# Compressed interaction network over gathered embeddings with a dense top network

A Trainium2 kernel in raw Bass, and a series of changes to it. Each change is traced through the code, then its result is given.

The batch of 512 examples is walked as four turns of four groups, each group holding four tiles of eight examples with 16 embedding values each. The pool engine gathers the embedding rows of the next turn, the tensor engine transposes them and contracts the field pairs into `cur0_ps`, and `contract1` multiplies that result, split into `chi` and `clo`, with the second-layer weights into the four banks of `t_ps`. The scalar and vector engines scale those banks by `xr` into the two halves of `prod`, the vector and pool engines sum them into `cur1`, and `contract_d`, `s_out` and `layer2` carry the sums over the embedding axis to the third layer; a dense network on the collected `z0t`, `z1t` and `z2t` closes the kernel. Each engine runs its own instruction stream, with the next group's first layer interleaved between the current group's tiles. Only counting semaphores, raised as instructions complete, order the engines against each other.

## The inputs

The reference program's inputs, by name, type and shape:

~~~text
dense_ctx: float32 [512, 16]
ids: int32 [512, 39]
tbl_0: float32 [1250, 16]
tbl_1: float32 [1250, 16]
tbl_2: float32 [125000, 16]
tbl_3: float32 [1250, 16]
tbl_4: float32 [1000, 16]
tbl_5: float32 [1000, 16]
tbl_6: float32 [12500, 16]
tbl_7: float32 [1250, 16]
tbl_8: float32 [12500, 16]
tbl_9: float32 [125000, 16]
tbl_10: float32 [125000, 16]
tbl_11: float32 [1250, 16]
tbl_12: float32 [12500, 16]
tbl_13: float32 [1250, 16]
tbl_14: float32 [12500, 16]
tbl_15: float32 [1000, 16]
tbl_16: float32 [12500, 16]
tbl_17: float32 [1250, 16]
tbl_18: float32 [1250, 16]
tbl_19: float32 [12500, 16]
tbl_20: float32 [1250, 16]
tbl_21: float32 [1250, 16]
tbl_22: float32 [1000, 16]
tbl_23: float32 [125000, 16]
tbl_24: float32 [12500, 16]
tbl_25: float32 [1250, 16]
tbl_26: float32 [1250, 16]
tbl_27: float32 [12500, 16]
tbl_28: float32 [1000, 16]
tbl_29: float32 [125000, 16]
tbl_30: float32 [125000, 16]
tbl_31: float32 [125000, 16]
tbl_32: float32 [1000, 16]
tbl_33: float32 [1250, 16]
tbl_34: float32 [125000, 16]
tbl_35: float32 [125000, 16]
tbl_36: float32 [12500, 16]
tbl_37: float32 [12500, 16]
tbl_38: float32 [12500, 16]
W_top1: float32 [400, 512]
b_top1: float32 [512]
W_top2: float32 [512, 256]
b_top2: float32 [256]
W_top3: float32 [256, 1]
L0_rec_f0: float32 [1521, 128]
L0_rec_f1: float32 [4992, 128]
L0_rec_f2: float32 [4992, 128]
~~~

## The kernel

This version passes the check below.

~~~python
from contextlib import ExitStack
import concourse.bass as bass
from concourse import mybir
ALU = mybir.AluOpType
ACT = mybir.ActivationFunctionType
AX = mybir.AxisListType
F32 = mybir.dt.float32
F32R = mybir.dt.float32r
I32 = mybir.dt.int32
U32 = mybir.dt.uint32
P = 128
NF = 39
D = 16
B = 512
H = 128
B8 = P // D
GT = 4
NG = B // (B8 * GT)
TG = P // (B8 * GT)
NTURN = NG // TG
GROWS = GT * P
LO = 64
KX = LO + NF
KREP = 3
NPAIR = KREP * NF
NJ = 7
NK = (NF + 1) // 2
LASTP = (NK - KREP * (NJ - 1)) * NF
FQ = 4
NQ = (NF + FQ - 1) // FQ
ACT_Q = [0, 2, 4, 5, 7, 9]
DVE_Q = [1, 3, 6, 8]
NSLOT = sum(min(FQ, NF - FQ * q) for q in ACT_Q)
HALF = (NSLOT + 1) // 2
NT = 4
F1 = NF + 1
HID1, HID2 = 512, 256
ND = 16
C_ID, C_MASK, C_SEL = 0, P, P + B8
C_SELX = C_SEL + (NJ + 1) * NPAIR
NC_CONST = C_SELX + F1
def fields(q):
    return range(FQ * q, min(FQ * q + FQ, NF))
def build(nc, ids, tables, consts, w0a, w0b, w1, w2, dense_t, wt1, bt1, wt2, bt2, wt3, out):
    with ExitStack() as ctx:
        def sb(name, shape, dt=F32):
            return ctx.enter_context(nc.sbuf_tensor(name, shape, dt))
        def ps(name, shape):
            return ctx.enter_context(nc.psum_tensor(name, shape, F32))
        def sem(name):
            return ctx.enter_context(nc.semaphore(name))
        t_ps = ps("t_ps", [P, NT, 512])
        b_ps = ps("b_ps", [P, 2, 512])
        cur0_ps = ps("cur0_ps", [P, 512])
        misc_ps = ps("misc_ps", [P, 512])
        s_ps = misc_ps[:, 0:F1 * B8]
        xr_ps = misc_ps[:, F1 * B8:F1 * B8 + GT * F1]
        w1hi = sb("w1hi", [P, NF * H], F32R)
        w1lo = sb("w1lo", [P, NF * H], F32R)
        w2_sb = sb("w2_sb", [P, NF, H])
        s_sb = sb("s_sb", [P, F1, P])
        w1_stage = s_sb[:, 0:NF, :].rearrange("p f m -> p (f m)")
        prod = sb("prod", [P, 2, NSLOT, H])
        stage = prod[:, :, :, :].rearrange("p a s m -> p (a s m)")
        c_stage = stage[:, 0:NC_CONST]
        w0a_st = stage[:, NC_CONST:NC_CONST + NJ * H]
        w0b_st = stage[:, NC_CONST + NJ * H:NC_CONST + 2 * NJ * H]
        ident = sb("ident", [P, P])
        mask = sb("mask", [P, B8])
        sel = sb("sel", [P, NC_CONST - C_SEL], F32R)
        selx = sel[0:KX, C_SELX - C_SEL:C_SELX - C_SEL + F1]
        w0s = sb("w0s", [P, NJ * H])
        idx = sb("idx", [P, NF], I32)
        e_sb = sb("e_sb", [P, NF, D])
        e2 = sb("e2", [P, D, KX])
        xt = sb("xt", [P, TG * GROWS], F32R)
        xs = sb("xs", [P, GROWS], F32R)
        a3 = sb("a3", [P, GROWS])
        z = sb("z", [P, 2, GROWS])
        chi = sb("chi", [P, GROWS], F32R)
        clo = sb("clo", [P, GROWS], F32R)
        xr = sb("xr", [P, GT, F1])
        xbd = sb("xbd", [P, 2, F1, B8])
        cur1 = sb("cur1", [P, 2, H])
        z0t = sb("z0t", [P, B])
        z1t = sb("z1t", [P, B])
        z2t = sb("z2t", [P, B])
        dt_sb = sb("dt_sb", [ND, B])
        wt1_sb = sb("wt1_sb", [P, 3, HID1])
        wt1d_sb = sb("wt1d_sb", [ND, HID1])
        wt2_sb = sb("wt2_sb", [P, HID1 // P, HID2])
        wt3_sb = sb("wt3_sb", [P, HID2 // P])
        b1_sb = sb("b1_sb", [P, HID1 // P])
        b2_sb = sb("b2_sb", [P, HID2 // P])
        h1t = stage[:, 0:HID1 // P * B].rearrange("p (n b) -> p n b", b=B)
        h2t = stage[:, HID1 // P * B:(HID1 + HID2) // P * B].rearrange("p (n b) -> p n b", b=B)
        y_sb = sb("y_sb", [1, B])
        START = 1
        idx_in = sem("idx_in")
        const_in = sem("const_in")
        w0_in = sem("w0_in")
        w1_in = sem("w1_in")
        w2_in = sem("w2_in")
        top_in = sem("top_in")
        gathered = sem("gathered")
        padded = sem("padded")
        consts_done = sem("consts_done")
        w0_added = sem("w0_added")
        w0_done = sem("w0_done")
        w1hi_done = sem("w1hi_done")
        w1lo_done = sem("w1lo_done")
        e2_hi = sem("e2_hi")
        e2_done = sem("e2_done")
        xt_mm = sem("xt_mm")
        xt_done = sem("xt_done")
        xs_done = sem("xs_done")
        a3_mm = sem("a3_mm")
        a3_done = sem("a3_done")
        xr_mm = sem("xr_mm")
        xr_done = sem("xr_done")
        b_mm = sem("b_mm")
        z_done = sem("z_done")
        z_used = sem("z_used")
        chi_done = sem("chi_done")
        clo_done = sem("clo_done")
        summed0 = sem("summed0")
        t_ready = sem("t_ready")
        act_done = sem("act_done")
        dve_done = sem("dve_done")
        halved = sem("halved")
        pool_step = sem("pool_step")
        cur1_done = sem("cur1_done")
        xbd_done = sem("xbd_done")
        s_mm = sem("s_mm")
        s_done = sem("s_done")
        out2_mm = sem("out2_mm")
        out2_done = sem("out2_done")
        h1_mm = sem("h1_mm")
        h1_done = sem("h1_done")
        h2_mm = sem("h2_mm")
        h2_done = sem("h2_done")
        y_mm = sem("y_mm")
        y_done = sem("y_done")
        y_out = sem("y_out")
        block = ctx.enter_context(nc.Block())
        def walk(eng, body):
            with eng.Fori(0, NG - TG, TG) as g0:
                with eng.Fori(0, TG - 1) as gi:
                    body(g0 + gi, gi, False, False)
                body(g0 + (TG - 1), TG - 1, True, False)
            with eng.Fori(0, TG - 1) as gi:
                body(gi + (NG - TG), gi, False, False)
            body(NG - 1, TG - 1, False, True)
        @block.sync
        def _(sp):
            sp.dma_start(idx[:, :], ids[0:P, :]).then_inc(idx_in, 16)
            sp.dma_start(c_stage, consts).then_inc(const_in, 16)
            sp.dma_start(w0a_st[0:NPAIR, :].rearrange("p (j m) -> p j m", m=H), w0a).then_inc(w0_in, 16)
            sp.dma_start(w0b_st[0:NPAIR, :].rearrange("p (j m) -> p j m", m=H), w0b).then_inc(w0_in, 16)
            sp.dma_start(w2_sb[:, :, :], w2.rearrange("(f h) m -> h f m", h=H)).then_inc(w2_in, 16)
            sp.dma_start(wt1_sb[:, :, :], wt1[0:3 * P, :].rearrange("(k p) n -> p k n", p=P)).then_inc(top_in, 16)
            sp.dma_start(wt1d_sb[:, :], wt1[3 * P:3 * P + ND, :]).then_inc(top_in, 16)
            sp.dma_start(wt2_sb[:, :, :], wt2.rearrange("(k p) n -> p k n", p=P)).then_inc(top_in, 16)
            sp.dma_start(wt3_sb[:, :], wt3).then_inc(top_in, 16)
            sp.dma_start(b1_sb[:, :], bt1).then_inc(top_in, 16)
            sp.dma_start(b2_sb[:, :], bt2).then_inc(top_in, 16)
            sp.dma_start(dt_sb[:, :], dense_t).then_inc(top_in, 16)
            with sp.Fori(1, NTURN) as turn:
                sp.wait_ge(gathered, turn * (16 * NF))
                sp.dma_start(idx[:, :], ids[bass.ts(turn, P), :]).then_inc(idx_in, 16)
            sp.wait_ge(y_done, 1)
            sp.dma_start(out, y_sb[:, :]).then_inc(y_out, 16)
            sp.wait_ge(y_out, 16)
        @block.gpsimd
        def _(pool):
            def gather(fs):
                for f in fs:
                    nc.gpsimd.indirect_dma_start(
                        out=e_sb[:, f, :], out_offset=None, in_=tables[f],
                        in_offset=bass.IndirectOffsetOnAxis(ap=idx[:, f:f + 1].bitcast(U32), axis=0),
                    ).then_inc(gathered, 16)
            def tile(t, s, xr_count):
                u = s % 2
                v = prod[:, u, :, :]
                pool.wait_ge(xr_done, xr_count)
                if not isinstance(t, int) or t >= 2:
                    pool.wait_ge(s_mm, t + (START - 1))
                nc.gpsimd.tensor_tensor(
                    xbd[:, u, :, :],
                    xr[:, s, :].rearrange("p (f o) -> p f o", o=1).broadcast_to([P, F1, B8]),
                    mask[:, :].rearrange("p (o b) -> p o b", o=1).broadcast_to([P, F1, B8]),
                    ALU.mult).then_inc(xbd_done, 1)
                pool.wait_ge(halved, t + 1)
                nc.gpsimd.tensor_tensor(v[:, 0:6, :], v[:, 0:6, :], v[:, 6:12, :], ALU.add).then_inc(pool_step, 1)
                pool.wait_ge(pool_step, t * 3 + 1)
                nc.gpsimd.tensor_tensor(v[:, 0:3, :], v[:, 0:3, :], v[:, 3:6, :], ALU.add).then_inc(pool_step, 1)
                pool.wait_ge(pool_step, t * 3 + 2)
                nc.gpsimd.tensor_tensor(v[:, 0, :], v[:, 0, :], v[:, 1, :], ALU.add).then_inc(pool_step, 1)
                pool.wait_ge(pool_step, t * 3 + 3)
                nc.gpsimd.tensor_tensor(cur1[:, u, :], v[:, 0, :], v[:, 2, :], ALU.add).then_inc(cur1_done, 1)
            def body(g, last, fs):
                for n in range(1, GT if last else GT + 1):
                    tile(g * GT + n, n % GT, g * 2 + (1, 1, 2, 3)[n - 1])
                    gather(fs[(n - 1) * len(fs) // GT:n * len(fs) // GT])
            pool.sem_inc(cur1_done, START)
            nc.gpsimd.memset(e2[:, :, NF:LO], 0.0).then_inc(padded, 1)
            nc.gpsimd.memset(xr[:, :, NF:F1], 1.0).then_inc(padded, 1)
            pool.wait_ge(idx_in, 16)
            gather(range(NF))
            pool.wait_ge(consts_done, 3)
            pool.wait_ge(padded, 2)
            tile(0, 0, 1)
            with pool.Fori(0, NG - TG, TG) as g0:
                pool.wait_ge(e2_done, pool.snap(g0 // TG) + 1)
                pool.wait_ge(idx_in, pool.snap(g0 // TG) * 16 + 32)
                for gi in range(TG):
                    body(g0 + gi, False, range(NF * gi // 3, NF * (gi + 1) // 3) if gi < 3 else [])
            with pool.Fori(NG - TG, NG - 1) as g:
                body(g, False, [])
            body(NG - 1, True, [])
        @block.scalar
        def _(act):
            def multiply(t, s, k):
                q = ACT_Q[k]
                act.wait_ge(t_ready, t * NQ + (q + 1))
                bank = (s * NQ + q) % NT
                for i, f in enumerate(fields(q)):
                    ins = nc.scalar.activation(prod[:, s % 2, FQ * k + i, :], t_ps[:, bank, i * H:(i + 1) * H],
                                               ACT.Copy, scale=xr[:, s, f:f + 1])
                ins.then_inc(act_done, 1)
            def xt_out(turn, ns):
                for n in ns:
                    act.wait_ge(xt_mm, turn * 4 + (n + 1))
                    nc.scalar.activation(
                        xt[0:KX, :].rearrange("p (t d b) -> p d t b", d=D, b=B8)[:, 4 * n:4 * n + 4],
                        b_ps[0:KX, n % 2, :].rearrange("p (d t b) -> p d t b", d=4, b=B8),
                        ACT.Copy).then_inc(xt_done, 1)
            def xs_copy(g, gi, turn):
                if not isinstance(g, int) or g > 0:
                    act.wait_ge(b_mm, g * NJ)
                act.wait_ge(xt_done, turn * 4 + 4)
                src = xt[0:KX, bass.ts(gi, GROWS)]
                nc.scalar.activation(xs[0:KX, :], src, ACT.Copy).then_inc(xs_done, 1)
            def a3_out(g):
                act.wait_ge(a3_mm, g + 1)
                nc.scalar.activation(a3[0:NPAIR, :], b_ps[0:NPAIR, 0, :], ACT.Copy).then_inc(a3_done, 1)
            def xr_out(g, lo, hi):
                act.wait_ge(xr_mm, g + 1)
                if not isinstance(g, int) or g > 0:
                    act.wait_ge(dve_done, g * (GT * len(DVE_Q)) - (GT - hi) * len(DVE_Q))
                    act.wait_ge(xbd_done, g * GT - (GT - hi))
                nc.scalar.activation(xr[:, lo:hi, 0:NF],
                                     xr_ps.rearrange("p (t f) -> p t f", f=F1)[:, lo:hi, 0:NF],
                                     ACT.Copy).then_inc(xr_done, 1)
            def chi_out(g, lo, hi):
                act.wait_ge(z_used, g * NJ + NJ)
                if hi == GT:
                    act.wait_ge(summed0, g + 1)
                if not isinstance(g, int) or g > 0:
                    act.wait_ge(t_ready, g * (GT * NQ) - (GT - hi) * NQ)
                nc.scalar.activation(chi[:, lo * P:hi * P], cur0_ps[:, lo * P:hi * P],
                                     ACT.Copy).then_inc(chi_done, 1)
            def s_out(t, col):
                act.wait_ge(s_mm, t + (START + 1))
                nc.scalar.activation(s_sb[:, :, bass.ds(col, B8)],
                                     s_ps.rearrange("p (f b) -> p f b", b=B8), ACT.Copy).then_inc(s_done, 1)
            def out2_out(turn):
                act.wait_ge(out2_mm, turn + 1)
                nc.scalar.activation(z2t[:, bass.ts(turn, P)], cur0_ps[:, 0:P], ACT.Copy)
                nc.scalar.activation(z1t[:, bass.ts(turn, P)], s_sb[:, NF, :], ACT.Copy).then_inc(out2_done, 1)
            def body(g, gi, turn, last):
                for n in range(1, GT if last else GT + 1):
                    t, s = g * GT + n, n % GT
                    act.wait_ge(cur1_done, t + (START - 1))
                    for k in range(len(ACT_Q)):
                        multiply(t, s, k)
                        if last:
                            pass
                        elif n == 1 and k in (2, 3) and turn:
                            xt_out(act.snap(g // TG) + 1, (2 * k - 4, 2 * k - 3))
                            if k == 3:
                                xs_copy(g + 1, 0, act.snap(g // TG) + 1)
                        elif n == 1 and k == 2:
                            xs_copy(g + 1, gi + 1, act.snap(g // TG))
                        elif n == 1 and k == 4:
                            a3_out(g + 1)
                        elif n == 3 and k == 3:
                            xr_out(g + 1, 0, GT - 1)
                        elif n == 3 and k == 4:
                            chi_out(g + 1, 0, GT - 1)
                        elif n == 4 and k == 1:
                            chi_out(g + 1, GT - 1, GT)
                        elif n == 4 and k == 3:
                            xr_out(g + 1, GT - 1, GT)
                    s_out(t - 1, gi * (GT * B8) + (n - 1) * B8)
                if turn:
                    out2_out(act.snap(g // TG))
            act.sem_inc(s_done, START)
            act.dma_start(w1_stage.rearrange("p (f m) -> p f m", m=H),
                          w1.rearrange("(f h) m -> h f m", h=H)).then_inc(w1_in, 16)
            act.wait_ge(w1_in, 16)
            nc.scalar.activation(w1hi[:, :], w1_stage, ACT.Copy).then_inc(w1hi_done, 1)
            xt_out(0, range(D // 4))
            xs_copy(0, 0, 0)
            a3_out(0)
            xr_out(0, 0, GT - 1)
            xr_out(0, GT - 1, GT)
            chi_out(0, 0, GT - 1)
            chi_out(0, GT - 1, GT)
            act.wait_ge(consts_done, 3)
            act.wait_ge(w0_done, 1)
            for k in range(len(ACT_Q)):
                multiply(0, 0, k)
            walk(act, body)
            s_out(NG * GT - 1, (TG * GT - 1) * B8)
            out2_out(NTURN - 1)
            for n in range(HID1 // P):
                act.wait_ge(h1_mm, n + 1)
                nc.scalar.activation(h1t[:, n, :], t_ps[:, n, :], ACT.Relu, bias=b1_sb[:, n:n + 1]).then_inc(h1_done, 1)
            for n in range(HID2 // P):
                act.wait_ge(h2_mm, n + 1)
                nc.scalar.activation(h2t[:, n, :], b_ps[:, n, :], ACT.Relu, bias=b2_sb[:, n:n + 1]).then_inc(h2_done, 1)
            act.wait_ge(y_mm, 1)
            nc.scalar.activation(y_sb[:, :], misc_ps[0:1, :], ACT.Copy).then_inc(y_done, 1)
        @block.vector
        def _(dve):
            def split_e(turn):
                dve.wait_ge(gathered, turn * (16 * NF) + 16 * NF)
                if not isinstance(turn, int) or turn > 0:
                    dve.wait_ge(xt_mm, turn * 4)
                src = e_sb[:, :, :].rearrange("p f d -> p d f")
                nc.vector.tensor_copy(e2[:, :, 0:NF].bitcast(F32R), src).then_inc(e2_hi, 1)
                dve.wait_ge(e2_hi, turn + 1)
                nc.vector.tensor_tensor(e2[:, :, LO:KX], src, e2[:, :, 0:NF], ALU.subtract).then_inc(e2_done, 1)
            def pair_product(g, j):
                dve.wait_ge(b_mm, g * NJ + (j + 1))
                if j == 0:
                    dve.wait_ge(a3_done, g + 1)
                if not isinstance(g, int) or g > 0 or j >= 2:
                    dve.wait_ge(z_used, g * NJ + max(j - 1, 0))
                n = NPAIR if j < NJ - 1 else LASTP
                nc.vector.tensor_tensor(z[0:n, j % 2, :], b_ps[0:n, (j + 1) % 2, :], a3[0:n, :],
                                        ALU.mult).then_inc(z_done, 1)
            def clo_out(g, lo, hi):
                dve.wait_ge(chi_done, g * 2 + (1 if hi < GT else 2))
                c = slice(lo * P, hi * P)
                nc.vector.tensor_tensor(clo[:, c], cur0_ps[:, c], chi[:, c].bitcast(F32),
                                        ALU.subtract).then_inc(clo_done, 1)
            def sum_cur0(g):
                dve.wait_ge(z_used, g * NJ + NJ)
                nc.vector.tensor_reduce(z0t[:, bass.ts(g, GT * B8)].rearrange("p (t b) -> p t b", b=B8),
                                        cur0_ps[:, :].rearrange("p (t d b) -> p t b d", d=D, b=B8),
                                        AX.X, ALU.add).then_inc(summed0, 1)
            def fused(t, s, k):
                q = DVE_Q[k]
                dve.wait_ge(t_ready, t * NQ + (q + 1))
                dve.wait_ge(act_done, t * len(ACT_Q) + (k + 1))
                bank = (s * NQ + q) % NT
                for i, f in enumerate(fields(q)):
                    v = prod[:, s % 2, FQ * k + i, :]
                    ins = nc.vector.scalar_tensor_tensor(out=v, in0=t_ps[:, bank, i * H:(i + 1) * H],
                                                         scalar=xr[:, s, f:f + 1], in1=v,
                                                         op0=ALU.mult, op1=ALU.add)
                ins.then_inc(dve_done, 1)
            def halve(t, s):
                dve.wait_ge(act_done, t * len(ACT_Q) + len(ACT_Q))
                dve.wait_ge(dve_done, t * len(DVE_Q) + len(DVE_Q))
                v = prod[:, s % 2, :, :]
                n = NSLOT - HALF
                nc.vector.tensor_tensor(v[:, 0:n, :], v[:, 0:n, :], v[:, HALF:NSLOT, :], ALU.add).then_inc(halved, 1)
            def body(g, gi, turn, last):
                for n in range(1, GT if last else GT + 1):
                    t, s = g * GT + n, n % GT
                    if n == 1 and turn:
                        split_e(dve.snap(g // TG) + 1)
                    for k in range(len(DVE_Q)):
                        fused(t, s, k)
                        if last:
                            pass
                        elif n == 1 and k == 3:
                            pair_product(g + 1, 0)
                        elif n == 2:
                            pair_product(g + 1, 1 + k)
                        elif n == 3 and k < 2:
                            pair_product(g + 1, 5 + k)
                        elif n == 3 and k == 3:
                            clo_out(g + 1, 0, GT - 1)
                        elif n == 4 and k == 1:
                            clo_out(g + 1, GT - 1, GT)
                    halve(t, s)
                    if n == 3 and not last:
                        sum_cur0(g + 1)
            dve.wait_ge(const_in, 16)
            nc.vector.tensor_copy(ident[:, :], c_stage[:, C_ID:C_ID + P]).then_inc(consts_done, 1)
            nc.vector.tensor_copy(mask[:, :], c_stage[:, C_MASK:C_MASK + B8]).then_inc(consts_done, 1)
            nc.vector.tensor_copy(sel[:, :], c_stage[:, C_SEL:NC_CONST]).then_inc(consts_done, 1)
            dve.wait_ge(w0_in, 32)
            nc.vector.tensor_tensor(w0s[0:NPAIR, :], w0a_st[0:NPAIR, :], w0b_st[0:NPAIR, :], ALU.add).then_inc(w0_added, 1)
            dve.wait_ge(w0_added, 1)
            nc.vector.tensor_copy(w0s[0:NF, 0:H], w0a_st[0:NF, 0:H]).then_inc(w0_done, 1)
            dve.wait_ge(w1hi_done, 1)
            nc.vector.tensor_tensor(w1lo[:, :], w1_stage, w1hi[:, :].bitcast(F32), ALU.subtract).then_inc(w1lo_done, 1)
            split_e(0)
            for j in range(NJ):
                pair_product(0, j)
            clo_out(0, 0, GT - 1)
            sum_cur0(0)
            clo_out(0, GT - 1, GT)
            for k in range(len(DVE_Q)):
                fused(0, 0, k)
            halve(0, 0)
            walk(dve, body)
        @block.tensor
        def _(pe):
            def transposes(turn, n):
                if n == 0:
                    pe.wait_ge(e2_done, turn + 1)
                    if not isinstance(turn, int) or turn > 0:
                        pe.wait_ge(z_done, turn * (TG * NJ))
                if n >= 2:
                    pe.wait_ge(xt_done, turn * 4 + (n - 1))
                for i in range(4):
                    ins = nc.tensor.transpose(b_ps[0:KX, n % 2, i * P:(i + 1) * P], e2[:, 4 * n + i, :], ident[:, :])
                ins.then_inc(xt_mm, 1)
            def spread_a(g):
                pe.wait_ge(xs_done, g + 1)
                if not isinstance(g, int) or g > 0:
                    pe.wait_ge(z_done, g * NJ)
                nc.tensor.matmul(b_ps[0:NPAIR, 0, :], sel[0:KX, 0:NPAIR], xs[0:KX, :],
                                 start=True, stop=True).then_inc(a3_mm, 1)
            def row_major(g):
                if not isinstance(g, int) or g > 0:
                    pe.wait_ge(xr_done, g * 2)
                    pe.wait_ge(s_done, g * GT - (GT - 1) + START)
                for i in range(GT):
                    ins = nc.tensor.matmul(xr_ps[:, i * F1:(i + 1) * F1], xs[0:KX, i * P:(i + 1) * P], selx,
                                           start=True, stop=True, skip_group_check=True)
                ins.then_inc(xr_mm, 1)
            def spread_b(g, j):
                if j == 1:
                    pe.wait_ge(a3_done, g + 1)
                if j >= 2:
                    pe.wait_ge(z_done, g * NJ + (j - 1))
                c = (1 + j) * NPAIR
                nc.tensor.matmul(b_ps[0:NPAIR, (j + 1) % 2, :], sel[0:KX, c:c + NPAIR], xs[0:KX, :],
                                 start=True, stop=True).then_inc(b_mm, 1)
            def contract0(g, j):
                if j == 0 and (not isinstance(g, int) or g > 0):
                    pe.wait_ge(clo_done, g * 2)
                pe.wait_ge(z_done, g * NJ + (j + 1))
                n = NPAIR if j < NJ - 1 else LASTP
                nc.tensor.matmul(cur0_ps[:, :], w0s[0:n, j * H:(j + 1) * H], z[0:n, j % 2, :],
                                 start=(j == 0), stop=(j == NJ - 1)).then_inc(z_used, 1)
            def free_bank(t, q):
                q, t = (q - NT, t) if q >= NT else (q - NT + NQ, t - 1)
                if isinstance(t, int) and t < 0:
                    return
                if q in ACT_Q:
                    pe.wait_ge(act_done, t * len(ACT_Q) + (ACT_Q.index(q) + 1))
                else:
                    pe.wait_ge(dve_done, t * len(DVE_Q) + (DVE_Q.index(q) + 1))
            def contract1(t, s, q):
                free_bank(t, q)
                c = slice(s * P, (s + 1) * P)
                w = slice(FQ * q * H, (fields(q)[-1] + 1) * H)
                o = t_ps[:, (s * NQ + q) % NT, 0:w.stop - w.start]
                nc.tensor.matmul(o, chi[:, c], w1hi[:, w], start=True, stop=False)
                nc.tensor.matmul(o, chi[:, c], w1lo[:, w], start=False, stop=False)
                nc.tensor.matmul(o, clo[:, c], w1hi[:, w], start=False, stop=True).then_inc(t_ready, 1)
            def contract_d(t, s):
                u = s % 2
                pe.wait_ge(cur1_done, t + (START + 1))
                pe.wait_ge(xbd_done, t + 1)
                pe.wait_ge(s_done, t + START)
                nc.tensor.matmul(s_ps, cur1[:, u, :], xbd[:, u, :, :].rearrange("p f b -> p (f b)"),
                                 start=True, stop=True, skip_group_check=True).then_inc(s_mm, 1)
            def layer2(g):
                pe.wait_ge(s_done, g * GT + (GT + START))
                for f in range(NF):
                    ins = nc.tensor.matmul(cur0_ps[:, 0:P], w2_sb[:, f, :], s_sb[:, f, :],
                                           start=(f == 0), stop=(f == NF - 1))
                ins.then_inc(out2_mm, 1)
            def body(g, gi, turn, last):
                for n in range(1, GT if last else GT + 1):
                    t, s = g * GT + n, n % GT
                    if n == 3:
                        pe.wait_ge(clo_done, g * 2 + 2)
                    if n == 4:
                        pe.wait_ge(clo_done, g * 2 + 3)
                    for q in range(NQ):
                        contract1(t, s, q)
                        if q == 8:
                            if n >= 3 and not last:
                                pe.wait_ge(xr_done, g * 2 + n)
                            contract_d(t - 1, (n - 1) % GT)
                        if last:
                            continue
                        if n == 1:
                            if turn and q in (2, 3, 4, 5):
                                transposes(pe.snap(g // TG) + 1, q - 2)
                            if q == 6:
                                spread_a(g + 1)
                            if q in (8, 9):
                                spread_b(g + 1, q - 8)
                        if (n, q) == (2, 4):
                            row_major(g + 1)
                        at = [(2, 0), (2, 3), (2, 5), (2, 8), (3, 0), (3, 3), (3, 5)]
                        if (n, q) in at:
                            j = at.index((n, q))
                            contract0(g + 1, j)
                            if j + 2 < NJ:
                                spread_b(g + 1, j + 2)
                if turn:
                    pe.wait_ge(clo_done, g * 2 + 4)
                    layer2(g)
            pe.sem_inc(s_mm, START)
            pe.wait_ge(consts_done, 3)
            pe.wait_ge(padded, 2)
            for n in range(D // 4):
                transposes(0, n)
            spread_a(0)
            row_major(0)
            spread_b(0, 0)
            spread_b(0, 1)
            pe.wait_ge(w0_done, 1)
            for j in range(NJ):
                contract0(0, j)
                if j + 2 < NJ:
                    spread_b(0, j + 2)
            pe.wait_ge(clo_done, 1)
            pe.wait_ge(w1lo_done, 1)
            for q in range(NQ):
                contract1(0, 0, q)
            pe.wait_ge(w2_in, 16)
            walk(pe, body)
            contract_d(NG * GT - 1, GT - 1)
            layer2(NG - 1)
            pe.wait_ge(top_in, 7 * 16)
            pe.wait_ge(out2_done, NTURN)
            for n in range(HID1 // P):
                c = slice(n * P, (n + 1) * P)
                for k, x in enumerate((z0t, z1t, z2t)):
                    nc.tensor.matmul(t_ps[:, n, :], wt1_sb[:, k, c], x[:, :], start=(k == 0), stop=False)
                nc.tensor.matmul(t_ps[:, n, :], wt1d_sb[:, c], dt_sb[:, :], start=False, stop=True).then_inc(h1_mm, 1)
            for n in range(HID2 // P):
                for k in range(HID1 // P):
                    if n == 0:
                        pe.wait_ge(h1_done, k + 1)
                    ins = nc.tensor.matmul(b_ps[:, n, :], wt2_sb[:, k, n * P:(n + 1) * P], h1t[:, k, :],
                                           start=(k == 0), stop=(k == HID1 // P - 1))
                ins.then_inc(h2_mm, 1)
            for k in range(HID2 // P):
                pe.wait_ge(h2_done, k + 1)
                ins = nc.tensor.matmul(misc_ps[0:1, :], wt3_sb[:, k:k + 1], h2t[:, k, :],
                                       start=(k == 0), stop=(k == HID2 // P - 1))
            ins.then_inc(y_mm, 1)
def _constants():
    import numpy as np
    c = np.zeros((P, NC_CONST), np.float32)
    c[:, C_ID:C_ID + P] = np.eye(P)
    for row in range(P):
        c[row, C_MASK + row % B8] = 1.0
    for p in range(NPAIR):
        f = p % NF
        for r in (f, LO + f):
            c[r, C_SEL + p] = 1.0
        for j in range(NJ):
            g = (f + KREP * j + p // NF) % NF
            for r in (g, LO + g):
                c[r, C_SEL + (1 + j) * NPAIR + p] = 1.0
    for f in range(NF):
        for r in (f, LO + f):
            c[r, C_SELX + f] = 1.0
    return c
def kernel(**inputs):
    import numpy as np
    import concourse.bacc as bacc
    from concourse.bass_utils import run_bass_kernel_spmd
    f0 = np.asarray(inputs["L0_rec_f0"])
    w0a = np.zeros((NPAIR, NJ, H), f0.dtype)
    w0b = np.zeros((NPAIR, NJ, H), f0.dtype)
    for j in range(NJ):
        for kk in range(KREP):
            k = KREP * j + kk
            if k < NK:
                f = np.arange(NF)
                g = (f + k) % NF
                w0a[kk * NF:(kk + 1) * NF, j] = f0[f * NF + g]
                w0b[kk * NF:(kk + 1) * NF, j] = f0[g * NF + f]
    nc = bacc.Bacc("TRN2", target_bir_lowering=False, num_devices=1)
    arrays = {}
    def dram(name, a):
        a = np.ascontiguousarray(a)
        arrays[name] = a
        return nc.dram_tensor(name, a.shape, mybir.dt.from_np(a.dtype), kind="ExternalInput").ap()
    def by_partition(a):
        return np.asarray(a).reshape(-1, P).T
    args = [
        dram("ids", inputs["ids"]),
        [dram(f"tbl_{f}", inputs[f"tbl_{f}"]) for f in range(NF)],
        dram("consts", _constants()),
        dram("w0a", w0a), dram("w0b", w0b),
        dram("w1", inputs["L0_rec_f1"]), dram("w2", inputs["L0_rec_f2"]),
        dram("dense_t", np.asarray(inputs["dense_ctx"]).T),
        dram("w_top1", inputs["W_top1"]), dram("b_top1", by_partition(inputs["b_top1"])),
        dram("w_top2", inputs["W_top2"]), dram("b_top2", by_partition(inputs["b_top2"])),
        dram("w_top3", by_partition(inputs["W_top3"])),
        nc.dram_tensor("y", (1, B), F32, kind="ExternalOutput").ap(),
    ]
    build(nc, *args)
    return run_bass_kernel_spmd(nc, [arrays], core_ids=[0]).results[0]["y"].reshape(B, 1)
~~~

## The check

Each version is built for the chip and then run in the instruction-level simulator with its race detector on. The run must end, and the outputs must be finite and agree with the reference within bounds. A version can fail by a data race (a PSUM bank conflict among them), a semaphore race, a deadlock, NaN or inf, wrong values, a read of memory that it has not written, or a refusal by the build. The simulator fills memory that was never written with NaN and refuses most reads of bytes that still belong to an earlier tile.

## Change 1, to the kernel above

~~~diff
--- before.py
+++ after.py
@@ -184,7 +184,7 @@
                 v = prod[:, u, :, :]
                 pool.wait_ge(xr_done, xr_count)
                 if not isinstance(t, int) or t >= 2:
-                    pool.wait_ge(s_mm, t + (START - 1))
+                    pool.wait_ge(s_mm, t - 1)
                 nc.gpsimd.tensor_tensor(
                     xbd[:, u, :, :],
                     xr[:, s, :].rearrange("p (f o) -> p f o", o=1).broadcast_to([P, F1, B8]),
@@ -202,7 +202,6 @@
                 for n in range(1, GT if last else GT + 1):
                     tile(g * GT + n, n % GT, g * 2 + (1, 1, 2, 3)[n - 1])
                     gather(fs[(n - 1) * len(fs) // GT:n * len(fs) // GT])
-            pool.sem_inc(cur1_done, START)
             nc.gpsimd.memset(e2[:, :, NF:LO], 0.0).then_inc(padded, 1)
             nc.gpsimd.memset(xr[:, :, NF:F1], 1.0).then_inc(padded, 1)
             pool.wait_ge(idx_in, 16)
@@ -261,7 +260,7 @@
                 nc.scalar.activation(chi[:, lo * P:hi * P], cur0_ps[:, lo * P:hi * P],
                                      ACT.Copy).then_inc(chi_done, 1)
             def s_out(t, col):
-                act.wait_ge(s_mm, t + (START + 1))
+                act.wait_ge(s_mm, t + 1)
                 nc.scalar.activation(s_sb[:, :, bass.ds(col, B8)],
                                      s_ps.rearrange("p (f b) -> p f b", b=B8), ACT.Copy).then_inc(s_done, 1)
             def out2_out(turn):
@@ -271,7 +270,7 @@
             def body(g, gi, turn, last):
                 for n in range(1, GT if last else GT + 1):
                     t, s = g * GT + n, n % GT
-                    act.wait_ge(cur1_done, t + (START - 1))
+                    act.wait_ge(cur1_done, t - 1)
                     for k in range(len(ACT_Q)):
                         multiply(t, s, k)
                         if last:
@@ -295,7 +294,6 @@
                     s_out(t - 1, gi * (GT * B8) + (n - 1) * B8)
                 if turn:
                     out2_out(act.snap(g // TG))
-            act.sem_inc(s_done, START)
             act.dma_start(w1_stage.rearrange("p (f m) -> p f m", m=H),
                           w1.rearrange("(f h) m -> h f m", h=H)).then_inc(w1_in, 16)
             act.wait_ge(w1_in, 16)
@@ -431,7 +429,7 @@
             def row_major(g):
                 if not isinstance(g, int) or g > 0:
                     pe.wait_ge(xr_done, g * 2)
-                    pe.wait_ge(s_done, g * GT - (GT - 1) + START)
+                    pe.wait_ge(s_done, g * GT - (GT - 1))
                 for i in range(GT):
                     ins = nc.tensor.matmul(xr_ps[:, i * F1:(i + 1) * F1], xs[0:KX, i * P:(i + 1) * P], selx,
                                            start=True, stop=True, skip_group_check=True)
@@ -469,13 +467,13 @@
                 nc.tensor.matmul(o, clo[:, c], w1hi[:, w], start=False, stop=True).then_inc(t_ready, 1)
             def contract_d(t, s):
                 u = s % 2
-                pe.wait_ge(cur1_done, t + (START + 1))
+                pe.wait_ge(cur1_done, t + 1)
                 pe.wait_ge(xbd_done, t + 1)
-                pe.wait_ge(s_done, t + START)
+                pe.wait_ge(s_done, t)
                 nc.tensor.matmul(s_ps, cur1[:, u, :], xbd[:, u, :, :].rearrange("p f b -> p (f b)"),
                                  start=True, stop=True, skip_group_check=True).then_inc(s_mm, 1)
             def layer2(g):
-                pe.wait_ge(s_done, g * GT + (GT + START))
+                pe.wait_ge(s_done, g * GT + GT)
                 for f in range(NF):
                     ins = nc.tensor.matmul(cur0_ps[:, 0:P], w2_sb[:, f, :], s_sb[:, f, :],
                                            start=(f == 0), stop=(f == NF - 1))
@@ -513,7 +511,6 @@
                 if turn:
                     pe.wait_ge(clo_done, g * 2 + 4)
                     layer2(g)
-            pe.sem_inc(s_mm, START)
             pe.wait_ge(consts_done, 3)
             pe.wait_ge(padded, 2)
             for n in range(D // 4):
~~~

The change deletes the three `sem_inc` calls that preload `cur1_done`, `s_done` and `s_mm` with `START`, and rewrites the waits on those semaphores without that offset. Two things are to be checked: whether every wait on the three semaphores drops by exactly the preload its semaphore loses, and whether the waits whose target becomes zero at the first tiles need no earlier increment.

`cur1_done` has two waits: the scalar one goes from t to `t - 1`, that of `contract_d` from t + 2 to `t + 1`. `s_mm` has two: the pool's goes from t to `t - 1`, that of `s_out` from t + 2 to `t + 1`. `s_done` has three, in `row_major`, `contract_d` and `layer2`, and each loses `START`. Every preload was 1 and the per-tile increments stay, so each of the seven waits opens on the same tile's event.

At t = 1 the scalar wait is for 0. Tile 1 fills `prod[:, 1]`, which starts at element 23 * 128 = 2944 of `stage`; the staged inputs end at 1112 + 2 * 896 = 2904, so that half has no earlier user. The pool's wait at t = 1 is also 0, and `xbd[:, 1]` has had no reader. `contract_d(0, 0)` waits for `s_done` 0, and `s_ps` holds no earlier sum. At t = 2 the scalar and pool waits ask for 1, the events of tile 0, whose halves are reused.

Verdict: it passes the check.

Result: the version passed the check.

## Change 2, to the kernel above

~~~diff
--- before.py
+++ after.py
@@ -144,13 +144,13 @@
         y_out = sem("y_out")
         block = ctx.enter_context(nc.Block())
         def walk(eng, body):
-            with eng.Fori(0, NG - TG, TG) as g0:
+            with eng.Fori(0, NTURN - 1) as turn:
                 with eng.Fori(0, TG - 1) as gi:
-                    body(g0 + gi, gi, False, False)
-                body(g0 + (TG - 1), TG - 1, True, False)
+                    body(turn, gi, False, False)
+                body(turn, TG - 1, True, False)
             with eng.Fori(0, TG - 1) as gi:
-                body(gi + (NG - TG), gi, False, False)
-            body(NG - 1, TG - 1, False, True)
+                body(NTURN - 1, gi, False, False)
+            body(NTURN - 1, TG - 1, False, True)
         @block.sync
         def _(sp):
             sp.dma_start(idx[:, :], ids[0:P, :]).then_inc(idx_in, 16)
@@ -210,11 +210,11 @@
             pool.wait_ge(consts_done, 3)
             pool.wait_ge(padded, 2)
             tile(0, 0, 1)
-            with pool.Fori(0, NG - TG, TG) as g0:
-                pool.wait_ge(e2_done, pool.snap(g0 // TG) + 1)
-                pool.wait_ge(idx_in, pool.snap(g0 // TG) * 16 + 32)
+            with pool.Fori(0, NTURN - 1) as turn:
+                pool.wait_ge(e2_done, turn + 1)
+                pool.wait_ge(idx_in, turn * 16 + 32)
                 for gi in range(TG):
-                    body(g0 + gi, False, range(NF * gi // 3, NF * (gi + 1) // 3) if gi < 3 else [])
+                    body(turn * TG + gi, False, range(NF * gi // 3, NF * (gi + 1) // 3) if gi < 3 else [])
             with pool.Fori(NG - TG, NG - 1) as g:
                 body(g, False, [])
             body(NG - 1, True, [])
@@ -268,7 +268,8 @@
                 act.wait_ge(out2_mm, turn + 1)
                 nc.scalar.activation(z2t[:, bass.ts(turn, P)], cur0_ps[:, 0:P], ACT.Copy)
                 nc.scalar.activation(z1t[:, bass.ts(turn, P)], s_sb[:, NF, :], ACT.Copy).then_inc(out2_done, 1)
-            def body(g, gi, turn, last):
+            def body(turn, gi, turns, last):
+                g = turn * TG + gi
                 for n in range(1, GT if last else GT + 1):
                     t, s = g * GT + n, n % GT
                     act.wait_ge(cur1_done, t + (START - 1))
@@ -276,12 +277,12 @@
                         multiply(t, s, k)
                         if last:
                             pass
-                        elif n == 1 and k in (2, 3) and turn:
-                            xt_out(act.snap(g // TG) + 1, (2 * k - 4, 2 * k - 3))
+                        elif n == 1 and k in (2, 3) and turns:
+                            xt_out(turn + 1, (2 * k - 4, 2 * k - 3))
                             if k == 3:
-                                xs_copy(g + 1, 0, act.snap(g // TG) + 1)
+                                xs_copy(g + 1, 0, turn + 1)
                         elif n == 1 and k == 2:
-                            xs_copy(g + 1, gi + 1, act.snap(g // TG))
+                            xs_copy(g + 1, gi + 1, turn)
                         elif n == 1 and k == 4:
                             a3_out(g + 1)
                         elif n == 3 and k == 3:
@@ -293,8 +294,8 @@
                         elif n == 4 and k == 3:
                             xr_out(g + 1, GT - 1, GT)
                     s_out(t - 1, gi * (GT * B8) + (n - 1) * B8)
-                if turn:
-                    out2_out(act.snap(g // TG))
+                if turns:
+                    out2_out(turn)
             act.sem_inc(s_done, START)
             act.dma_start(w1_stage.rearrange("p (f m) -> p f m", m=H),
                           w1.rearrange("(f h) m -> h f m", h=H)).then_inc(w1_in, 16)
@@ -368,11 +369,12 @@
                 v = prod[:, s % 2, :, :]
                 n = NSLOT - HALF
                 nc.vector.tensor_tensor(v[:, 0:n, :], v[:, 0:n, :], v[:, HALF:NSLOT, :], ALU.add).then_inc(halved, 1)
-            def body(g, gi, turn, last):
+            def body(turn, gi, turns, last):
+                g = turn * TG + gi
                 for n in range(1, GT if last else GT + 1):
                     t, s = g * GT + n, n % GT
-                    if n == 1 and turn:
-                        split_e(dve.snap(g // TG) + 1)
+                    if n == 1 and turns:
+                        split_e(turn + 1)
                     for k in range(len(DVE_Q)):
                         fused(t, s, k)
                         if last:
@@ -480,7 +482,8 @@
                     ins = nc.tensor.matmul(cur0_ps[:, 0:P], w2_sb[:, f, :], s_sb[:, f, :],
                                            start=(f == 0), stop=(f == NF - 1))
                 ins.then_inc(out2_mm, 1)
-            def body(g, gi, turn, last):
+            def body(turn, gi, turns, last):
+                g = turn * TG + gi
                 for n in range(1, GT if last else GT + 1):
                     t, s = g * GT + n, n % GT
                     if n == 3:
@@ -496,8 +499,8 @@
                         if last:
                             continue
                         if n == 1:
-                            if turn and q in (2, 3, 4, 5):
-                                transposes(pe.snap(g // TG) + 1, q - 2)
+                            if turns and q in (2, 3, 4, 5):
+                                transposes(turn + 1, q - 2)
                             if q == 6:
                                 spread_a(g + 1)
                             if q in (8, 9):
@@ -510,7 +513,7 @@
                             contract0(g + 1, j)
                             if j + 2 < NJ:
                                 spread_b(g + 1, j + 2)
-                if turn:
+                if turns:
                     pe.wait_ge(clo_done, g * 2 + 4)
                     layer2(g)
             pe.sem_inc(s_mm, START)
~~~

The change makes `walk` and the pool's main loop iterate over `turn`, with group numbers computed as `turn * TG + gi` and the `snap(g // TG)` expressions replaced by `turn`. Two things are to be checked: whether all four compute engines derive the same `g` for each group, the peeled last turn included, and whether the pool's `e2_done` and `idx_in` waits name the right turn before its gathers.

In `walk`, `turn` takes 0, 1, 2 and `gi` 0 to 2, followed by `TG - 1`; the peeled part passes `NTURN - 1` = 3. The scalar, vector and tensor bodies each form `g = turn * TG + gi`, so they meet groups 0 to 11 and then 12 to 15. The pool passes `turn * TG + gi` for `gi` in `range(TG)`, groups 0 to 11, then 12 to 14 from `pool.Fori(NG - TG, NG - 1)` and 15 from `body(NG - 1, True, [])`. All four engines agree, and for each of these groups `g // TG` is `turn`.

The pool's gathers inside turn p fetch the rows of turn p + 1. They overwrite `e_sb`, last read by `split_e` of turn p, whose second instruction brings `e2_done` to p + 1: the wait asks for `turn + 1`. They read the index block of turn p + 1. The sync engine posts 16 for block 0 and 16 for each later one, so that block is present at 16 * (p + 2), which is `turn * 16 + 32`. Both waits name the right turn.

Verdict: it passes the check.

Result: the version passed the check.

## Change 3, on top of change 2

~~~diff
--- before.py
+++ after.py
@@ -482,8 +482,7 @@
                     ins = nc.tensor.matmul(cur0_ps[:, 0:P], w2_sb[:, f, :], s_sb[:, f, :],
                                            start=(f == 0), stop=(f == NF - 1))
                 ins.then_inc(out2_mm, 1)
-            def body(turn, gi, turns, last):
-                g = turn * TG + gi
+            def body(g, gi, turn, last):
                 for n in range(1, GT if last else GT + 1):
                     t, s = g * GT + n, n % GT
                     if n == 3:
@@ -493,30 +492,33 @@
                     for q in range(NQ):
                         contract1(t, s, q)
                         if q == 8:
-                            if n >= 3 and not last:
-                                pe.wait_ge(xr_done, g * 2 + n)
                             contract_d(t - 1, (n - 1) % GT)
                         if last:
                             continue
                         if n == 1:
-                            if turns and q in (2, 3, 4, 5):
-                                transposes(turn + 1, q - 2)
-                            if q == 6:
+                            if turn and q in (2, 3, 4, 5):
+                                transposes(pe.snap(g // TG) + 1, q - 2)
+                            if q == 9:
                                 spread_a(g + 1)
-                            if q in (8, 9):
-                                spread_b(g + 1, q - 8)
-                        if (n, q) == (2, 4):
-                            row_major(g + 1)
-                        at = [(2, 0), (2, 3), (2, 5), (2, 8), (3, 0), (3, 3), (3, 5)]
-                        if (n, q) in at:
-                            j = at.index((n, q))
-                            contract0(g + 1, j)
-                            if j + 2 < NJ:
-                                spread_b(g + 1, j + 2)
-                if turns:
+                                row_major(g + 1)
+                                spread_b(g + 1, 0)
+                        if n == 2:
+                            if q == 0:
+                                spread_b(g + 1, 1)
+                            if q in (2, 4, 6, 8):
+                                contract0(g + 1, q // 2 - 1)
+                                spread_b(g + 1, q // 2 + 1)
+                        if n == 3:
+                            if q == 0:
+                                contract0(g + 1, 4)
+                                spread_b(g + 1, 6)
+                            if q == 2:
+                                contract0(g + 1, 5)
+                            if q == 4:
+                                contract0(g + 1, 6)
+                if turn:
                     pe.wait_ge(clo_done, g * 2 + 4)
                     layer2(g)
-            pe.sem_inc(s_mm, START)
             pe.wait_ge(consts_done, 3)
             pe.wait_ge(padded, 2)
             for n in range(D // 4):
~~~

The change gives the tensor `body` a `g` parameter in place of `turn`, reschedules its next-group matmuls, and drops its `xr_done` wait before `contract_d` and `pe.sem_inc(s_mm, START)`. Two things are to be checked: whether `s_mm` reaches the counts `s_out` awaits without depending on a later `contract_d`, and whether the first argument that `walk` passes is the group number the tensor `body` expects.

Without `pe.sem_inc(s_mm, START)`, `s_mm` counts only `contract_d`. In tile 1 the tensor engine issues `contract_d(0, 0)` at `q == 8`, bringing `s_mm` to 1. At `q == 9` it issues `spread_a(g + 1)` and then `row_major(g + 1)`, whose wait is `g * GT - (GT - 1) + START` = 2 on `s_done`. The scalar preload supplies 1; the second must come from `s_out` of tile 0, at the end of the scalar engine's tile 1. That `s_out` waits for `s_mm` at `t + (START + 1)` = 2. The second increment is `contract_d(1, 1)`, at `q == 8` of tile 2, behind the waiting `row_major`. The tensor engine waits for the scalar engine and the scalar engine for the tensor engine.

`walk` passes `turn` first, so the tensor `g` stays 0 through groups 0 to 3 while the other engines count `turn * TG + gi`. That is a second fault, yet group 0 is numbered 0 either way. The dropped `xr_done` wait would first act at `n == 3`. The circle closes in tile 1, before both, and the kernel deadlocks.

Verdict: it deadlocks.

Result: the version deadlocked.

~~~text
DeadlockException: Deadlock detected!
simulate(): machine quiescent with 16 timeline(s) still parked — deadlock:
  Core 0: PE waits for ACT, ACT waits for PE.
  The program has branches, so an instruction said to be still to come may never run.
  Core 0: PE is stuck at I-3131 (Matmult, kernel.py:438): s_done (Sem136) is 1 and must be >= 2. ACT I-1029 (Activation, kernel.py:265) would add 1, but comes 1 instruction after I-4308, where ACT is stuck; 15 more instructions would add to it.
  Core 0: ACT is stuck at I-4308 (FusedRegOps, just before kernel.py:265): s_mm (Sem135) is 1 and must be >= 2. PE I-3107 (Matmult, kernel.py:477) adds 1 on each pass of its loop, and PE is stuck in that loop at I-3131; 15 more instructions would add to it.
  Core 0: DVE is stuck at I-2027 (RegisterAlu, just before kernel.py:343): b_mm (Sem122) is 7 and mu
~~~

## Change 4, on top of change 1

~~~diff
--- before.py
+++ after.py
@@ -95,7 +95,6 @@
         h1t = stage[:, 0:HID1 // P * B].rearrange("p (n b) -> p n b", b=B)
         h2t = stage[:, HID1 // P * B:(HID1 + HID2) // P * B].rearrange("p (n b) -> p n b", b=B)
         y_sb = sb("y_sb", [1, B])
-        START = 1
         idx_in = sem("idx_in")
         const_in = sem("const_in")
         w0_in = sem("w0_in")
@@ -285,7 +284,6 @@
                             a3_out(g + 1)
                         elif n == 3 and k == 3:
                             xr_out(g + 1, 0, GT - 1)
-                        elif n == 3 and k == 4:
                             chi_out(g + 1, 0, GT - 1)
                         elif n == 4 and k == 1:
                             chi_out(g + 1, GT - 1, GT)
~~~

The change deletes the `START` constant and moves `chi_out(g + 1, 0, GT - 1)` one step earlier in the scalar engine's order, directly behind `xr_out` at `n == 3`, `k == 3`. Two things are to be checked: whether no expression still reads `START`, and whether the `z_used` count `chi_out` awaits can be reached before the scalar engine runs its remaining `multiply` calls of that tile.

The kernel reads `START` in ten expressions: three `sem_inc` calls and seven waits. In the version this change starts from, the three calls are gone and the waits read `t - 1`, `t + 1`, `t`, `g * GT - (GT - 1)` and `g * GT + GT`. No reader is left, so the name can go.

After multiply `k == 3`, `chi_out(g + 1, 0, GT - 1)` waits for `z_used` at (g + 1) * 7 + 7, the `contract0` with j = 6 that the tensor engine issues at (3, 5). Reaching it takes `contract1` of quarters 0 to 5. Quarters 4 and 5 reuse the banks of quarters 0 and 1, freed by multiply 0 and `fused` 0. The j = 6 product is `pair_product(g + 1, 5 + k)` at `k` = 1, behind `fused` 1, which needs quarter 3 and multiply 1. `spread_b` with j = 6 was issued at (3, 0). Nothing here depends on multiplies 4 and 5. The other wait, `t_ready` at 40g + 30, covers the group's first three tiles, issued before tile 3. `chi_out` proceeds.

Verdict: it passes the check.

Result: the version passed the check.

## Change 5, on top of change 4

~~~diff
--- before.py
+++ after.py
@@ -284,6 +284,7 @@
                             a3_out(g + 1)
                         elif n == 3 and k == 3:
                             xr_out(g + 1, 0, GT - 1)
+                        elif n == 3 and k == 4:
                             chi_out(g + 1, 0, GT - 1)
                         elif n == 4 and k == 1:
                             chi_out(g + 1, GT - 1, GT)
~~~

The change moves `chi_out(g + 1, 0, GT - 1)` from directly behind `xr_out` at `k == 3` to its own branch after the `k == 4` multiply of the `n == 3` tile. Two things are to be checked: whether `clo_out` on the vector engine can wait for `chi_done` without holding up that `multiply`, and whether `contract1` has finished reading the `chi` columns being overwritten.

In tile 3 the vector engine reaches `clo_out(g + 1, 0, GT - 1)` after `fused` 3 and waits there for `chi_done` at (g + 1) * 2 + 1. Multiply 4 of that tile is quarter 7. Its `contract1` reuses the bank of quarter 3, which `fused` 1 frees, and `fused` 1 stands in front of `clo_out`. The `contract0` with j = 6 at (3, 5) needs `pair_product` 6, which is also in front. Multiply 4 therefore runs, `z_used` reaches the count `chi_out` awaits, and `chi_done` rises while the vector engine waits.

The overwritten columns are 0 to 383, read by `contract1` with s = 0, 1, 2, that is tiles 4g to 4g + 2. `chi_out` waits for `t_ready` at (g + 1) * 40 - 10 = 40g + 30, the tenth quarter of tile 4g + 2. The increment sits on the last of each quarter's three matmuls, and matmuls complete in program order, as the Trainium skill's page "TensorE: Matmul & The Clock Gate" states, so every such read has ended. Tile 4g + 3 reads columns 384 to 511, which this call leaves alone.

Verdict: it passes the check.

Result: the version passed the check.
